# A change to a kernel

A Trainium2 kernel in raw Bass. Each change is traced through the code before it is run; then its result is given, and at the end why.

## The inputs

From the reference program:

~~~python
kernel_name = 'mk_seq_preln_d1_jaxref_r8_788ef5'
~~~

The reference program's inputs, by name, type and shape:

~~~text
L0_attn_x: float32 [16, 256, 256]
L0_attn_wq: float32 [256, 256]
L0_attn_wk: float32 [256, 256]
L0_attn_wv: float32 [256, 256]
L0_attn_wo: float32 [256, 256]
L0_ffn_gate_cp: float32 [2033]
L0_ffn_up_cp: float32 [2033]
L0_ffn_down_cp: float32 [2033]
~~~

## The kernel

This version passes the check below. Parts that the changes do not touch are left out, as marked.

~~~python
from contextlib import ExitStack
import numpy as np
import concourse.bass as bass
from concourse import mybir
F32 = mybir.dt.float32
F32R = mybir.dt.float32r
BF16 = mybir.dt.bfloat16
ALU = mybir.AluOpType
ACT = mybir.ActivationFunctionType
AX = mybir.AxisListType
B, S, D = 16, 256, 256
H, DH = 16, 16
INTER = 1024
WINDOW = 32
AHEAD = WINDOW // 2
EPS = 1e-5
SCALE = DH ** -0.5
NEG = -1e30
SEQS = 2
T = SEQS * S
TURNS = B // SEQS
TT = T // 128
KB = D // 128
IB = INTER // 128
NP = H // 2
NG = H // 4
J1 = 128 - AHEAD
W1 = S - J1
STACK = 64
MROW = 3 * DH
COMPRESSION = 128.9
NW = INTER * D
NC = max(16, int(NW / COMPRESSION))
NI = NC - 1
def spline_grid():
    t = np.linspace(0.0, NC - 1.0, NW, dtype=np.float64)
    i = np.clip(np.floor(t).astype(np.int64), 0, NC - 2)
    f = (t - i).astype(np.float32)
    first = np.searchsorted(i, np.arange(NI))
    return i, f, first, np.append(first[1:], NW) - first
GRID_I, GRID_F, FIRST, COUNT = spline_grid()
LEN = int(COUNT.min())
GI = -(-NI // 128)
assert COUNT.max() == LEN + 1
def fraction_table():
    table = np.zeros((GI * 128, LEN + 1), np.float32)
    for i in range(NI):
        table[i, :COUNT[i]] = GRID_F[FIRST[i]:FIRST[i] + COUNT[i]]
    return np.ascontiguousarray(table.reshape(GI, 128, LEN + 1).transpose(1, 0, 2)).reshape(128, -1)
def spline_runs():
    runs, i = [], 0
    while i < NI:
        n = 1
        while i + n < NI and (i + n) % 128 and FIRST[i + n] - FIRST[i] == LEN * n:
            n += 1
        runs.append((i, n))
        i += n
    return runs
N_S = SEQS * NP * 2
N_G = SEQS * NG
S1_AHEAD = 5
NORM = [("ln1a", 0), ("ln1b", 0), ("ln1a", 1), ("ln1b", 1)]
FRONT = ([("zt", 0), ("zt", 1)]
         + [("qk", i) for i in range(4)] + [("load", s) for s in range(SEQS)]
         + [("s1", i) for i in range(2 * S1_AHEAD)])
LATE = [("ot", 2), ("ot", 3), ("on", 1), ("ln2b", 0), ("xr", 1), ("wo", 2), ("wo", 3), ("z2", 0),
        ("ln2a", 1), ("ln2b", 1), ("z2", 1)]
def order(back, front, norm, early=()):
    early = dict(early)
    def chosen(*steps):
        out = []
        for name in " ".join(steps).split():
            what = name.rstrip("0123456789")
            step = (what.rstrip("_"), int(name[len(what):]))
            if step in LATE or step[0] in ("gua", "gu", "ic", "dna", "dn"):
                there = back
            elif step[0] in ("x", "ln1a", "ln1b"):
                there = norm
            elif step[0] in ("zt", "qk", "load") or (step[0] == "s1" and step[1] < 2 * S1_AHEAD):
                there = front
            else:
                there = True
            out += ([step] if there else []) + early.get(step, [])
        return out
    def pair(k):
        return f"s1_{2 * k} s1_{2 * k + 1}"
    steps = chosen("xr1 ot2 v0", pair(5), "ot3 v1 ln2b0", pair(6), "on1 v2 v3 zt0 wo2 wo3 zt1", pair(7),
                   "qk0 ln2a1 mt0 qk1 ln2b1 z2_0 qk2 z2_1 qk3 x0")
    steps += chosen("gua0 gu0 gua1 gu1 gua2 gu2 ic0 gua3 gu3 gua4 gu4 ic1 gua5 gu5")
    fill = ["gua6 ic2", "gu6", "gua7", "gu7", "gua8 ic3", "gu8", "gua9 gu9", "av0", "gua10 ic4", "gu10", "gua11 gu11",
            "av1", "gua12 ic5", "gu12", "gua13 gu13", "av2"]
    for h in range(NP):
        steps += chosen(f"sc{h}", fill[2 * h], pair(NP + h), fill[2 * h + 1])
    steps += chosen("mt1 load0 gua14 gu14 ic6 av3 gua15 gu15 ic7")
    fill = ["dna0", "ln1a0", "dna1", "ot0 ln1a1", "dn0 ln1b0", "ot1 ln1b1", "dn1", "av4", "dna2", "on0", "dn2", "av5 xr0", "dna3", "dn3",
            "av6", ""]
    for h in range(NP, 2 * NP):
        steps += chosen(f"sc{h}", fill[2 * (h - NP)])
        if h >= 2 * NP - S1_AHEAD:
            steps += chosen(pair(h - 2 * NP + S1_AHEAD))
        steps += chosen(fill[2 * (h - NP) + 1])
    steps += chosen("load1 wo0 av7 wo1 ln2a0")
    return steps + early.get("end", [])
BACK_ONLY = (LATE + [(what, i) for ib in range(IB)
                     for what, i in (("gua", 2 * ib), ("gu", 2 * ib), ("gua", 2 * ib + 1), ("gu", 2 * ib + 1), ("ic", ib))]
             + [(what, j) for j in range(TT) for what in ("dna", "dn")])
def at(turn, each, n):
    t, off = turn
    return t * each + (off * each + n + 1)
def build(nc, x, wqk, wv, wo, points, fractions, ident, identb, upper, out):
    ctx = ExitStack()
    with ctx:
        def sb(name, shape, dt=F32):
            return ctx.enter_context(nc.sbuf_tensor(name, shape, dt))
        def sem(name):
            return ctx.enter_context(nc.semaphore(name))
        qk_scratch = nc.dram_tensor("qk_scratch", (2, SEQS, 2, 2, DH, NP, S), F32, kind="Internal").ap()
        w_scratch = nc.dram_tensor("w_scratch", (3, NW), F32, kind="Internal").ap()
        ID = sb("ID", [128, 128])
        IDB = sb("IDB", [128, 128], BF16)
        UP = sb("UP", [128, 128], BF16)
        WQKh = sb("WQKh", [128, KB, 2 * D], F32R)
        WQKl = sb("WQKl", [128, KB, 2 * D], F32R)
        WV = sb("WV", [128, KB, 2 * D], F32R)
        WO = sb("WO", [128, KB, 2 * D], F32R)
        WGUh = sb("WGUh", [128, 2, KB, INTER], F32R)
        WGUl = sb("WGUl", [128, 2, KB, INTER], F32R)
        WD = sb("WD", [128, IB, 2 * D], F32R)
        X = sb("X", [128, TT, D])
        X1 = sb("X1", [128, TT, D])
        Z = sb("Z", [128, TT, D])
        ST, MV, VE, RSTD = ([sb(f"{n}{i}", [128, TT] + w) for i in range(2)]
                            for n, w in (("ST", [6]), ("MV", [2]), ("VE", []), ("RSTD", [])))
        HALF = sb("HALF", [128, SEQS])
        ZT = sb("ZT", [128, 2, KB, T], F32R)
        YT = sb("YT", [128, 2, KB, T], F32R)
        QKE = sb("QKE", [128, 2, T], F32R)
        QM = sb("QM", [128, NP, 2, T], F32R)
        KS = sb("KS", [128, NP, T], F32R)
        V = sb("V", [128, TT, H, 2, DH])
        M = sb("M", [128, SEQS, 2, H])
        P0 = sb("P0", [128, 2, 4, S])
        P1 = sb("P1", [128, 2, 4, W1])
        OT = sb("OT", [128, NG, S])
        R = sb("R", [128, H])
        VC = sb("VC", [128, D])
        MT = VC[0:H, :]
        QK_OUT = [i.rearrange("p j d -> p (j d)").rearrange("p (a t) -> p a t", a=2).bitcast(F32R)
                  for i in (P0[:, 0, :, :], P0[:, 1, :, :], QKE[:, :, :], X[:, :, :])]
        with ExitStack() as early:
            FR = early.enter_context(nc.sbuf_tensor("FR", [128, GI, LEN + 1], F32))
            SW = early.enter_context(nc.sbuf_tensor("SW", [128, 3, GI, LEN + 1], F32))
            CP = early.enter_context(nc.sbuf_tensor("CP", [128, 3, 4, GI], F32))
            CO = early.enter_context(nc.sbuf_tensor("CO", [128, 3, 3, GI], F32))
            CT = early.enter_context(nc.sbuf_tensor("CT", [128, 3, GI], F32))
        WN = SW[:, :, :, :].rearrange("p m g s -> p (m g s)")[:, 0:3 * 2 * INTER].rearrange(
            "p (m c) -> p m c", m=3)
        GU = sb("GU", [128, 2, T])
        IN = sb("IN", [128, IB, 2, T], F32R)
        RAW = P0[:, :, :, :].rearrange("p a b c -> p (a b c)")
        bank = [ctx.enter_context(nc.psum_tensor(f"bank{i}", [128, 512], F32)) for i in range(8)]
        S_BANK = bank[0:2]
        AV_BANK = bank[2]
        TURN_BANK = bank[3]
        LIN_BANK = bank[4:8]
        TURN_KT = TURN_BANK[:].rearrange("p (k t) -> p k t", k=KB)
        const_loaded, raw_loaded, points_loaded, w_stored, wn_loaded = map(sem, (
            "const_loaded", "raw_loaded", "points_loaded", "w_stored", "wn_loaded"))
        x_loaded = sem("x_loaded")
        xr_loaded, m_loaded, y_stored, qm_loaded, ks_loaded, zero_loaded = (
            [sem(f"{n}{s}") for s in range(SEQS)]
            for n in ("xr_loaded", "m_loaded", "y_stored", "qm_loaded", "ks_loaded", "zero_loaded"))
        qk_stored = [sem(f"qk_stored{n}") for n in range(4)]
        filled, raw_high, raw_low, coef_done, affine_done, cubic_done, spline_done, wt_done, wt_high, wt_low = map(
            sem, ("filled", "raw_high", "raw_low", "coef_done", "affine_done", "cubic_done", "spline_done",
                  "wt_done", "wt_high", "wt_low"))
        z_turned, qk_done, v_prod, s1_done, mt_turned, st_done, av_done, o_turned, on_turned, wo_prod = map(sem, (
            "z_turned", "qk_done", "v_prod", "s1_done", "mt_turned", "st_done", "av_done", "o_turned",
            "on_turned", "wo_prod"))
        z2_turned, gu_prod, dn_prod = map(sem, ("z2_turned", "gu_prod", "dn_prod"))
        z_high, qk_high, v_half, exp_done, ot_done, on_high, z2_high, tanh_done, in_high = map(
            sem, ("z_high", "qk_high", "v_half", "exp_done", "ot_done", "on_high", "z2_high",
                  "tanh_done", "in_high"))
        step_done, z_low, qk_split, v_done, max_done, mt_done, o_done, on_low, x1_done, z2_low = map(sem, (
            "step_done", "z_low", "qk_split", "v_done", "max_done", "mt_done", "o_done", "on_low", "x1_done",
            "z2_low"))
        gate_done, up_done, y_done, bn_on = map(sem, ("gate_done", "up_done", "y_done", "bn_on"))
        var_done, rstd_done, rows_done = ([sem(f"{n}{i}") for i in range(2)] for n in ("var", "rstd", "rows"))
        sel_done, in_low, pool_on = map(sem, ("sel_done", "in_low", "pool_on"))
        loop_sems = [x_loaded,
                     z_turned, qk_done, v_prod, s1_done, mt_turned, st_done, av_done, o_turned, on_turned,
                     wo_prod, z2_turned, gu_prod, dn_prod, z_high, qk_high, v_half, exp_done, ot_done, on_high,
                     z2_high, tanh_done, in_high, step_done, z_low, qk_split, v_done,
                     max_done, mt_done, o_done, on_low, x1_done, z2_low, gate_done, up_done, y_done, sel_done,
                     in_low] + var_done + rstd_done + rows_done + xr_loaded + m_loaded + y_stored + qk_stored
        loop_sems += qm_loaded + ks_loaded + zero_loaded
        DMA = 16
        N_QS, N_QM, N_ZERO, N_M = 2 * SEQS * DMA, 4 * DMA, 2 * DMA, 2 * DMA
        runs = spline_runs()
        extra = [int(i) for i in np.nonzero(COUNT == LEN + 1)[0]]
        W_PIECES = [(i, n, 0, LEN) for i, n in runs] + [(i, 1, LEN, 1) for i in extra]
        W_CHUNK = 6
        N_CHUNKS = -(-len(W_PIECES) // W_CHUNK)
        stores = [("ws", i) for i in range(N_CHUNKS)]
        EARLY = {("v", 3): [("sd", 2), ("sb", 2)], ("mt", 0): stores[0:1],
                 ("sc", 1): stores[1:2], ("sc", 3): stores[2:3], ("sc", 5): stores[3:4], ("sc", 6): stores[4:5],
                 ("sc", 8): stores[5:6], ("sc", 9): stores[6:7], ("sc", 10): stores[7:] + [("wl", 0)],
                 "end": [("wt", u) for u in range(12)]}
        LOADS = [("raw", 0)] + NORM
        STARTUP = (FRONT + [("x", 0)] + NORM
                   + [("co", 0), ("sa", 0), ("sa", 1), ("sa", 2), ("sd", 0), ("sb", 0), ("sd", 1), ("sb", 1)])
        FIRST_TURN = order(False, True, True, EARLY)
        MIDDLE_TURN = order(True, True, True)
        LAST_FRONT = order(True, True, False)
        LAST_TURN = order(True, False, False)
        def values(tile, h):
            return V[:, tile, h, :, :].rearrange("p a c -> p (a c)")
        def spline_bank(u):
            b = LIN_BANK[u % 4][:, :]
            return b if u < 8 else b.rearrange("p (a n) -> p a n", a=2)
        def spline_part(u, part):
            if u < 8:
                m, kb, half = u // 4, u // 2 % 2, u % 2
                return (WGUh, WGUl)[part][:, m, kb, half * 512:(half + 1) * 512]
            ib = 2 * (u - 8)
            return WD[:, ib:ib + 2, part * D:(part + 1) * D]
        def seq(buf, part, s):
            return buf[:, part, :, s * S:(s + 1) * S]
        def raw(i, n):
            return RAW[:, i * KB * D:(i + n) * KB * D].rearrange("p (k c) -> p k c", k=KB)
        def run(eng, turn):
            turn(LOADS, None, None, None, (0, 0))
            turn(STARTUP, None, None, (0, 0), (0, 1))
            turn(FIRST_TURN, None, (0, 0), (0, 1), (0, 2))
            with eng.Fori(1, TURNS - 2) as t:
                turn(MIDDLE_TURN, (t, -1), (t, 0), (t, 1), (t, 2))
            turn(LAST_FRONT, (TURNS - 3, 0), (TURNS - 2, 0), (TURNS - 1, 0), None)
            turn(LAST_TURN, (TURNS - 2, 0), (TURNS - 1, 0), None, None)
            turn(BACK_ONLY, (TURNS - 1, 0), None, None, None)
        block = ctx.enter_context(nc.Block())
        @block.sync
        def _(sp):
            def rows_of(dram, turn, s=None):
                t, off = turn
                first, n = (0, T) if s is None else (s * S, S)
                if isinstance(t, int):
                    a = (t + off) * T + first
                    v = dram[a:a + n, :]
                else:
                    v = dram[bass.ds(t * T + (off * T + first), n), :]
                return v.rearrange("(j p) d -> p j d", p=128)
            def turn(steps, b, m, f, g):
                for what, n in steps:
                    c = b if (what, n) in LATE else m
                    if what == "raw":
                        sp.dma_start(X[:], rows_of(x, (0, 0))).then_inc(x_loaded, DMA)
                        for dst, src in ((ID, ident), (IDB, identb), (UP, upper)):
                            sp.dma_start(dst[:], src).then_inc(const_loaded, DMA)
                        for i, k, w in ((0, 2, wqk), (2, 1, wv), (3, 1, wo)):
                            sp.dma_start(raw(i, k), w.rearrange("(k p) c -> p k c", p=128)).then_inc(raw_loaded, DMA)
                        sp.dma_start(CP[:], points.rearrange("p (m k g) -> p m k g", m=3, k=4)).then_inc(points_loaded, DMA)
                        sp.dma_start(FR[:], fractions.rearrange("p (g s) -> p g s", g=GI)).then_inc(points_loaded, DMA)
                    elif what == "x":
                        sp.wait_ge(qk_stored[3], at(g, N_QS, 0))
                        sp.dma_start(X[:], rows_of(x, g)).then_inc(x_loaded, DMA)
                    elif what == "mt":
                        sp.wait_ge(mt_done, at(m, SEQS, n + 1))
                        for a in range(2):
                            r = STACK * a + MROW
                            sp.dma_start(QM[r:r + 1, :, a, n * S:(n + 1) * S].bitcast(F32),
                                         MT[a * NP:(a + 1) * NP, :]).then_inc(m_loaded[n], DMA)
                    elif what == "qk":
                        sp.wait_ge(qk_split, at(f, 4, n + 1))
                        w, half = divmod(n, 2)
                        for s in range(SEQS):
                            for part in range(2):
                                sp.dma_start(qk_scratch[w, s, part, :, :, half * 4:half * 4 + 4, :].rearrange(
                                    "a d p t -> p (a d) t"), QK_OUT[n][:, part, s * S:(s + 1) * S].bitcast(F32)
                                ).then_inc(qk_stored[n], DMA)
                    elif what == "load":
                        if m is not None:
                            sp.wait_ge(st_done, at(m, N_S, (n + 1) * 2 * NP))
                        else:
                            sp.wait_ge(filled, 3)
                        tokens = slice(n * S, (n + 1) * S)
                        for a in range(2):
                            r, z = STACK * a + MROW, STACK * (1 - a)
                            sp.dma_start(QM[r:r + 1, :, a, tokens].bitcast(F32),
                                         QM[z:z + 1, :, a, tokens].bitcast(F32)).then_inc(zero_loaded[n], DMA)
                        if n == 0:
                            for i in range(4):
                                sp.wait_ge(qk_stored[i], at(f, N_QS, N_QS))
                        for a in range(2):
                            r = STACK * a
                            q, k = qk_scratch[0, n, :, a], qk_scratch[1, n, :, a]
                            sp.dma_start(QM[r:r + 2 * DH, :, a, tokens].bitcast(F32), q).then_inc(qm_loaded[n], DMA)
                            sp.dma_start(QM[r + 2 * DH:r + 3 * DH, :, a, tokens].bitcast(F32), q[0]).then_inc(qm_loaded[n], DMA)
                            sp.dma_start(KS[r:r + DH, :, tokens].bitcast(F32), k[0]).then_inc(ks_loaded[n], DMA)
                            sp.dma_start(KS[r + DH:r + 3 * DH, :, tokens].bitcast(F32), k).then_inc(ks_loaded[n], DMA)
                    elif what == "dn" and n % 2:
                        s = n // 2
                        sp.wait_ge(y_done, at(b, TT, n + 1))
                        sp.dma_start(rows_of(out, b, s), X1[:, 2 * s:2 * s + 2, :]).then_inc(y_stored[s], DMA)
                    elif what == "xr":
                        if n == 1:
                            sp.wait_ge(y_stored[n], at(c, DMA, 0))
                        elif b is not None:
                            sp.wait_ge(y_stored[n], at(b, DMA, DMA))
                        sp.dma_start(X1[:, 2 * n:2 * n + 2, :], rows_of(x, c, n)).then_inc(xr_loaded[n], DMA)
                    elif what == "ws":
                        if n == 0:
                            sp.wait_ge(spline_done, 3)
                        for i, k, a, w in W_PIECES[n * W_CHUNK:(n + 1) * W_CHUNK]:
                            column, p = divmod(i, 128)
                            c = int(FIRST[i]) + a
                            sp.dma_start(w_scratch[:, c:c + k * w].rearrange("m (p s) -> p m s", s=w),
                                         SW[p:p + k, :, column, a:a + w], allow_slow_non_contiguous=w == 1).then_inc(w_stored, DMA)
                    elif what == "wl":
                        sp.wait_ge(w_stored, DMA * len(W_PIECES))
                        for i, w in enumerate((D, D, INTER)):
                            sp.dma_start(WN[:, i, :].rearrange("p (o c) -> p o c", c=w),
                                         w_scratch[i, :].rearrange("(o p c) -> p o c", p=128, c=w)).then_inc(wn_loaded, DMA)
            for i in loop_sems:
                sp.sem_inc(i, 1)
            run(sp, turn)
            for s in range(SEQS):
                sp.wait_ge(y_stored[s], 1 + DMA * TURNS)
        @block.gpsimd
        def _(pool):
            nc.gpsimd.memset(HALF[:], -0.5).then_inc(filled, 1)
            nc.gpsimd.memset(QM[:].bitcast(F32), 0.0).then_inc(filled, 1)
            pool.wait_ge(filled, 2)
            nc.gpsimd.memset(KS[32:64, :, :].bitcast(F32), 1.0).then_inc(filled, 1)
            pool.wait_ge(filled, 3)
            nc.gpsimd.memset(KS[96:128, :, :].bitcast(F32), 1.0).then_inc(filled, 1)
            pool.wait_ge(filled, 4)
            nc.gpsimd.memset(V[:, :, :, 1, :], 1.0).then_inc(filled, 1)
            def turn(steps, b, m, f, g):
                for what, n in steps:
                    c = b if (what, n) in LATE else m
                    if what in ("ln1a", "ln2a"):
                        i, own = (0, g) if what == "ln1a" else (1, c)
                        j = slice(2 * n, 2 * n + 2)
                        pool.wait_ge(var_done[i], at(own, SEQS, n + 1))
                        nc.gpsimd.tensor_tensor(RSTD[i][:, j], VE[i][:, j], HALF[:], ALU.pow).then_inc(rstd_done[i], 1)
                    elif what == "sc" and n % 2:
                        k = n // 2 % 2
                        pool.wait_ge(exp_done, at(m, N_S, 2 * (n + 1)))
                        pool.sem_inc(pool_on, 1)
                        nc.gpsimd.affine_select(out=P0[:, k, :, 0:J1], in_=P0[:, k, :, 0:J1], pattern=[[0, 4], [1, J1]],
                                                compare_op=ALU.is_ge, fill=0.0, base=AHEAD,
                                                channel_multiplier=-1).then_inc(sel_done, 1)
                        nc.gpsimd.affine_select(out=P1[:, k, :, 0:128], in_=P1[:, k, :, 0:128], pattern=[[0, 4], [1, 128]],
                                                compare_op=ALU.is_ge, fill=0.0, base=J1 + AHEAD - 128,
                                                channel_multiplier=-1).then_inc(sel_done, 1)
                    elif what == "ic":
                        pool.wait_ge(in_high, at(b, IB, n + 1))
                        nc.gpsimd.tensor_tensor(IN[:, n, 1, :], GU[:, n % 2, :], IN[:, n, 0, :].bitcast(F32),
                                                ALU.subtract).then_inc(in_low, 1)
            run(pool, turn)
        @block.scalar
        def _(act):
            copy = lambda dst, src: nc.scalar.activation(dst, src, ACT.Copy)
            def turn(steps, b, m, f, g):
                for what, n in steps:
                    c = b if (what, n) in LATE else m
                    if what == "raw":
                        act.wait_ge(raw_loaded, 3 * DMA)
                        copy(WQKh[:], raw(0, 2)).then_inc(raw_high, 1)
                        copy(WV[:, :, 0:D], raw(2, 1)).then_inc(raw_high, 1)
                        copy(WO[:, :, 0:D], raw(3, 1)).then_inc(raw_high, 1)
                    elif what == "sa":
                        if n == 0:
                            act.wait_ge(points_loaded, 2 * DMA)
                            act.wait_ge(coef_done, 8)
                        for k in range(GI):
                            i = nc.scalar.activation(SW[:, n, k, :], FR[:, k, :], ACT.Identity,
                                                     bias=CO[:, n, 1, k:k + 1], scale=CO[:, n, 2, k:k + 1])
                        i.then_inc(affine_done, 1)
                    elif what == "sb":
                        act.wait_ge(cubic_done, 2 * n + 2)
                        for k in range(GI):
                            p = CP[:, n, 1, k:k + 1] if n < 2 else CT[:, n, k:k + 1]
                            i = nc.scalar.activation(SW[:, n, k, :], SW[:, n, k, :], ACT.Identity, bias=p,
                                                     scale=0.5 if n < 2 else 0.25)
                        i.then_inc(spline_done, 1)
                    elif what == "wt":
                        act.wait_ge(wt_done, n + 1)
                        copy(spline_part(n, 0), spline_bank(n)).then_inc(wt_high, 1)
                    elif what == "zt":
# ... lines 391 to 393 left out
                        copy(seq(ZT, 0, n), TURN_KT).then_inc(z_high, 1)
                    elif what == "qk":
                        act.wait_ge(qk_done, at(f, 4, n + 1))
                        if n == 2:
# ... lines 398 to 446 left out
        def _(dve):
# ... lines 448 to 451 left out
            def low(dst, src, high):
                return tt(dst, src, high.bitcast(F32), ALU.subtract)
            def turn(steps, b, m, f, g):
                whole = steps is not MIDDLE_TURN
                step = [0]
                def own(i):
                    step[0] += 1
                    i.then_inc(step_done, 1)
                    if whole:
                        dve.wait_ge(step_done, 1 + base[0] + step[0])
                    else:
                        dve.wait_ge(step_done, f[0] * N_STEP + (1 + base[0] - N_STEP + step[0]))
                def coef(i):
                    coefs[0] += 1
                    i.then_inc(coef_done, 1)
                    dve.wait_ge(coef_done, coefs[0])
                def cubic(i):
                    cubics[0] += 1
                    i.then_inc(cubic_done, 1)
                    dve.wait_ge(cubic_done, cubics[0])
                def residual(j, done):
                    own(tt(X1[:, j, :], X1[:, j, :], LIN_BANK[j][:, D:2 * D], ALU.add))
                    tt(X1[:, j, :], X1[:, j, :], LIN_BANK[j][:, 0:D], ALU.add).then_inc(done, 1)
                for what, n in steps:
                    c = b if (what, n) in LATE else m
                    if what == "raw":
                        dve.wait_ge(raw_high, 3)
                        low(WQKl[:], raw(0, 2), WQKh[:]).then_inc(raw_low, 1)
                        low(WV[:, :, D:2 * D], raw(2, 1), WV[:, :, 0:D]).then_inc(raw_low, 1)
                        low(WO[:, :, D:2 * D], raw(3, 1), WO[:, :, 0:D]).then_inc(raw_low, 1)
                    elif what == "co":
                        dve.wait_ge(points_loaded, 2 * DMA)
                        p0, p1, p2, p3 = (CP[:, :, i, :] for i in range(4))
                        a1, a2, a3 = (CO[:, :, i, :] for i in range(3))
                        coef(tt(a1, p2, p0, ALU.subtract))
# ... lines 487 to 492 left out
                        coef(ts(CT[:], p1, 0.5, None, ALU.mult))
                    elif what == "sd":
                        dve.wait_ge(affine_done, n + 1)
                        cubic(tt(SW[:, n], SW[:, n], FR[:], ALU.mult))
                        for k in range(GI):
                            i = stt(out=SW[:, n, k, :], in0=SW[:, n, k, :], scalar=CO[:, n, 0, k:k + 1],
                                    in1=FR[:, k, :], op0=ALU.add, op1=ALU.mult)
                        cubic(i)
                    elif what == "wt":
                        dve.wait_ge(wt_high, n + 1)
                        low(spline_part(n, 1), spline_bank(n), spline_part(n, 0)).then_inc(wt_low, 1)
                    elif what in ("ln1a", "ln2a"):
                        i, src = (0, X) if what == "ln1a" else (1, X1)
                        if what == "ln1a":
                            if n == 0:
                                dve.wait_ge(x_loaded, at(g, DMA, DMA))
                        else:
                            dve.wait_ge(x1_done, at(c, TT, 2 * n + 2))
                        js = (2 * n, 2 * n + 1)
                        for j in js:
# ... lines 513 to 529 left out
                    elif what == "qk":
                        dve.wait_ge(qk_high, at(f, 4, n + 1))
                        low(QK_OUT[n][:, 1, :], LIN_BANK[n][:], QK_OUT[n][:, 0, :]).then_inc(qk_split, 1)
                    elif what == "v":
                        dve.wait_ge(v_half, at(m, TT, n + 1))
# ... lines 535 to 564 left out
                    elif what == "wo":
                        if n % 2 == 0:
                            dve.wait_ge(xr_loaded[n // 2], at(c, DMA, DMA))
                        dve.wait_ge(wo_prod, at(c, TT, n + 1))
                        residual(n, x1_done)
# ... lines 570 to 582 left out
                    elif what == "dn":
                        dve.wait_ge(dn_prod, at(b, TT, n + 1))
                        if n == 0:
                            dve.wait_ge(x1_done, at(b, TT, TT))
                        residual(n, y_done)
                if whole:
# ... lines 589 to 593 left out
            N_STEP = 2 * SEQS + 2 * SEQS + TT + TT + TT
            run(dve, turn)
        @block.tensor
        def _(pe):
            mm = nc.tensor.matmul
            turn_to = nc.tensor.transpose
            def turn_rows(src, s, done):
                for k in range(KB):
                    for it in range(2):
                        i = turn_to(TURN_BANK[:, k * S + it * 128:k * S + (it + 1) * 128],
                                    src[:, 2 * s + it, k * 128:(k + 1) * 128], ID[:])
                i.then_inc(done, 1)
            def columns(b, part, wh, wl, act, done):
                for kb in part:
                    mm(b[:], wh[:, kb], act[:, 0, kb, :], start=kb == 0, stop=False)
                    mm(b[:], wh[:, kb], act[:, 1, kb, :], start=False, stop=False)
                    i = mm(b[:], wl[:, kb], act[:, 0, kb, :], start=False, stop=kb == KB - 1)
                if part[-1] == KB - 1:
                    i.then_inc(done, 1)
            def rows(b, blocks, part, act, w, done=None):
                for k in part:
                    if k < blocks - 1:
                        mm(b[:], act(k, 0), w[:, k, :], start=k == 0, stop=False, skip_group_check=True)
                    mm(b[:, 0:D], act(k, 1), w[:, k, 0:D], start=False, stop=False, skip_group_check=True)
                if part[-1] == blocks - 1:
                    mm(b[:], act(k, 0), w[:, k, :], start=False, stop=True, skip_group_check=True).then_inc(done, 1)
            def turn(steps, b, m, f, g):
                for what, n in steps:
                    c = b if (what, n) in LATE else m
                    if what == "raw":
                        pe.wait_ge(const_loaded, 3 * DMA)
                    elif what == "zt":
                        pe.wait_ge(rows_done[0], at(f, TT, 2 * n + 2))
# ... lines 627 to 633 left out
                    elif what == "qk":
# ... lines 635 to 637 left out
                        if n >= 2 and b is not None:
                            pe.wait_ge(x1_done, at(b, TT, n + 1))
                        elif m is not None and n == 0:
                            pe.wait_ge(v_done, at(m, TT, TT))
                        cols = slice(n * 128, (n + 1) * 128)
                        columns(LIN_BANK[n], range(KB), WQKh[:, :, cols], WQKl[:, :, cols], ZT, qk_done)
                    elif what == "v":
                        if b is None:
                            pe.wait_ge(qk_split, at(m, 4, (n + 2) % 4 + 1))
                        elif n == 0:
                            pe.wait_ge(x1_done, at(b, TT, 2))
                        rows(LIN_BANK[(n + 2) % 4], KB, range(KB), lambda k, part: ZT[:, part, k, n * 128:(n + 1) * 128], WV, v_prod)
                    elif what == "s1":
# ... lines 651 to 658 left out
                        if n < 2 * S1_AHEAD and m is not None:
                            pe.wait_ge(exp_done, at(m, N_S, N_S - 2 * S1_AHEAD + n + 1))
                        elif 2 <= n < 2 * NP:
                            pe.wait_ge(max_done, at(own_turn, N_S, n - 1))
# ... lines 663 to 685 left out
                    elif what == "sc":
# ... lines 687 to 689 left out
                        for jt in range(2):
# ... lines 691 to 694 left out
                            elif f is not None and n > 2 * NP - S1_AHEAD:
                                pe.wait_ge(max_done, at(f, N_S, u - 1 - N_S + 2 * S1_AHEAD))
                            else:
                                pe.wait_ge(exp_done, at(m, N_S, u - 1))
                            mm(S_BANK[jt][:, 0:2 * w], KS[:, p, s * S + jt * 128:s * S + jt * 128 + 128],
                               QM[:, p, :, s * S + (S - w):s * S + S], start=True, stop=True).then_inc(st_done, 1)
                    elif what == "av":
                        if n == 0:
                            pe.wait_ge(filled, 5)
                            pe.wait_ge(v_done, at(m, TT, TT))
                        pe.wait_ge(sel_done, at(m, 2 * N_G, 2 * n + 2))
# ... lines 706 to 727 left out
                    elif what == "wo":
                        if n % 2 == 0:
                            pe.wait_ge(on_low, at(c, SEQS, n // 2 + 1))
                        if n >= 2 and m is not None:
                            pe.wait_ge(v_done, at(m, TT, n - 1))
                        elif n >= 2:
                            pe.wait_ge(y_done, at((c[0] - 1, c[1]), TT, n + 1))
                        elif b is not None:
                            pe.wait_ge(y_done, at(b, TT, n + 1))
                        else:
                            pe.wait_ge(qk_split, at(f, 4, n + 1))
                        rows(LIN_BANK[n], KB, range(KB), lambda k, part: YT[:, part, k, n * 128:(n + 1) * 128], WO, wo_prod)
                    elif what == "z2":
                        pe.wait_ge(rows_done[1], at(c, TT, 2 * n + 2))
                        if n == 0 and m is not None:
                            pe.wait_ge(mt_done, at(m, SEQS, 1))
                        elif n == 0:
                            pe.wait_ge(on_low, at(c, SEQS, SEQS))
                        else:
                            pe.wait_ge(z2_low, at(c, SEQS, 1))
                        turn_rows(Z, n, z2_turned)
                    elif what in ("gua", "gu"):
                        if n == 0:
                            pe.wait_ge(z2_low, at(b, SEQS, SEQS))
                        if what == "gua" and n >= 4:
                            pe.wait_ge((gate_done, up_done)[n % 2], at(b, IB, n // 2 - 1))
                        elif what == "gua" and f is not None:
                            pe.wait_ge(qk_split, at(f, 4, n + 1))
                        elif what == "gua" and n == 0:
                            pe.wait_ge(x1_done, at(b, TT, TT))
                            if m is not None:
                                pe.wait_ge(v_done, at(m, TT, TT))
                        cols = slice(n // 2 * 128, (n // 2 + 1) * 128)
# ... lines 761 to 764 left out
                            pe.wait_ge((gate_done, up_done)[n % 2], at(b, IB, IB - 1 + n // 2))
                        if n == 0:
                            pe.wait_ge(in_low, at(b, IB, IB // 2 if what == "dna" else IB))
                        rows(LIN_BANK[n], IB, range(IB // 2) if what == "dna" else range(IB // 2, IB),
                             lambda k, part: IN[:, k, part, n * 128:(n + 1) * 128], WD, dn_prod)
                    elif what == "wt":
                        if n == 0:
                            pe.wait_ge(wn_loaded, 3 * DMA)
                            pe.wait_ge(qk_split, at(f, 4, 4))
                            pe.wait_ge(x1_done, at(m, TT, 2))
                        elif n >= 4:
                            pe.wait_ge(wt_low, n - 3)
                        for q in range(4):
                            if n < 8:
                                w, kb, ob = n // 4, n // 2 % 2, n % 2 * 4 + q
                                src = WN[:, w, ob * D + kb * 128:ob * D + kb * 128 + 128]
                            else:
                                ib, hb = 2 * (n - 8) + q // 2, q % 2
                                src = WN[:, 2, hb * INTER + ib * 128:hb * INTER + ib * 128 + 128]
                            i = turn_to(LIN_BANK[n % 4][:, q * 128:(q + 1) * 128], src, ID[:])
                        i.then_inc(wt_done, 1)
                        if n == 11:
                            pe.wait_ge(wt_low, 12)
            run(pe, turn)
def kernel(L0_attn_x, L0_attn_wq, L0_attn_wk, L0_attn_wv, L0_attn_wo, L0_ffn_gate_cp, L0_ffn_up_cp,
           L0_ffn_down_cp):
    import ml_dtypes
    import concourse.bacc as bacc
    from concourse.bass_utils import run_bass_kernel_spmd
    def windows(cp):
        cp = np.asarray(cp)
        at = np.clip(np.arange(GI * 128)[None, :] + np.arange(-1, 3)[:, None], 0, NC - 1)
        return cp[at].reshape(4, GI, 128)
    points = np.stack([windows(c) for c in (L0_ffn_gate_cp, L0_ffn_up_cp, L0_ffn_down_cp)])
    arrays = {
        "x": np.asarray(L0_attn_x).reshape(B * S, D),
        "wqk": np.concatenate([np.asarray(L0_attn_wq).T, np.asarray(L0_attn_wk).T], axis=1),
        "wv": np.asarray(L0_attn_wv).T,
        "wo": np.asarray(L0_attn_wo).T,
        "points": points.transpose(3, 0, 1, 2).reshape(128, -1),
        "fractions": fraction_table(),
        "ident": np.eye(128, dtype=np.float32),
        "identb": np.eye(128, dtype=ml_dtypes.bfloat16),
        "upper": (np.triu(np.ones((128, 128)), 1) * NEG).astype(ml_dtypes.bfloat16),
    }
    arrays = {k: np.ascontiguousarray(v) for k, v in arrays.items()}
    nc = bacc.Bacc("TRN2", target_bir_lowering=False, num_devices=1)
    args = [nc.dram_tensor(k, v.shape, mybir.dt.from_np(v.dtype), kind="ExternalInput").ap()
            for k, v in arrays.items()]
    out = nc.dram_tensor("out", (B * S, D), F32, kind="ExternalOutput").ap()
    build(nc, *args, out)
    r = run_bass_kernel_spmd(nc, [arrays], core_ids=[0])
    return r.results[0]["out"].reshape(B, S, D)
~~~

## The check

Each version is built for the chip and then run in the instruction-level simulator with its race detector on. The run must end, and the outputs must be finite and agree with the reference within bounds. A version can fail by a data race, a semaphore race, a deadlock, NaN or inf, wrong values, a read of memory that it has not written, or a refusal by the build. The simulator fills memory that was never written with NaN and refuses most reads of bytes that still belong to an earlier tile.

## Change 1, to the kernel above

~~~diff
--- before.py
+++ after.py
@@ -61,8 +61,7 @@
 S1_AHEAD = 5
 NORM = [("ln1a", 0), ("ln1b", 0), ("ln1a", 1), ("ln1b", 1)]
 FRONT = ([("zt", 0), ("zt", 1)]
-         + [("qk", i) for i in range(4)] + [("load", s) for s in range(SEQS)]
-         + [("s1", i) for i in range(2 * S1_AHEAD)])
+         + [("qk", i) for i in range(4)] + [("load", s) for s in range(SEQS)])
 LATE = [("ot", 2), ("ot", 3), ("on", 1), ("ln2b", 0), ("xr", 1), ("wo", 2), ("wo", 3), ("z2", 0),
         ("ln2a", 1), ("ln2b", 1), ("z2", 1)]
 def order(back, front, norm, early=()):
@@ -201,14 +200,15 @@
         W_PIECES = [(i, n, 0, LEN) for i, n in runs] + [(i, 1, LEN, 1) for i in extra]
         W_CHUNK = 6
         N_CHUNKS = -(-len(W_PIECES) // W_CHUNK)
+        POOL_CHUNKS = (1, 3, 5)
         stores = [("ws", i) for i in range(N_CHUNKS)]
-        EARLY = {("v", 3): [("sd", 2), ("sb", 2)], ("mt", 0): stores[0:1],
-                 ("sc", 1): stores[1:2], ("sc", 3): stores[2:3], ("sc", 5): stores[3:4], ("sc", 6): stores[4:5],
-                 ("sc", 8): stores[5:6], ("sc", 9): stores[6:7], ("sc", 10): stores[7:] + [("wl", 0)],
-                 "end": [("wt", u) for u in range(12)]}
+        first = [("s1", i) for i in range(2 * S1_AHEAD)]
         LOADS = [("raw", 0)] + NORM
-        STARTUP = (FRONT + [("x", 0)] + NORM
-                   + [("co", 0), ("sa", 0), ("sa", 1), ("sa", 2), ("sd", 0), ("sb", 0), ("sd", 1), ("sb", 1)])
+        STARTUP = (FRONT[:2] + [("fill", 0), ("split", 0)] + FRONT[2:] + [("x", 0), ("co", 0), ("sa", 0), ("sa", 1), ("sd", 0), ("sd", 1)]
+                   + first + [("sa", 2), ("sb", 0), ("sd", 2)] + NORM)
+        EARLY = {("v", 3): [("sb", 1)], ("qk", 3): [("sb", 2)], "end": [("wt", u) for u in range(12)]}
+        EARLY.update({("sc", h): [stores[h]] for h in range(N_CHUNKS)})
+        EARLY["sc", 9] = [("wl", 0)]
         FIRST_TURN = order(False, True, True, EARLY)
         MIDDLE_TURN = order(True, True, True)
         LAST_FRONT = order(True, True, False)
@@ -238,6 +238,12 @@
             turn(LAST_TURN, (TURNS - 2, 0), (TURNS - 1, 0), None, None)
             turn(BACK_ONLY, (TURNS - 1, 0), None, None, None)
         block = ctx.enter_context(nc.Block())
+        def store(queue, n):
+            for i, k, a, w in W_PIECES[n * W_CHUNK:(n + 1) * W_CHUNK]:
+                column, p = divmod(i, 128)
+                c = int(FIRST[i]) + a
+                queue.dma_start(w_scratch[:, c:c + k * w].rearrange("m (p s) -> p m s", s=w),
+                             SW[p:p + k, :, column, a:a + w], allow_slow_non_contiguous=w == 1).then_inc(w_stored, DMA)
         @block.sync
         def _(sp):
             def rows_of(dram, turn, s=None):
@@ -307,14 +313,9 @@
                         elif b is not None:
                             sp.wait_ge(y_stored[n], at(b, DMA, DMA))
                         sp.dma_start(X1[:, 2 * n:2 * n + 2, :], rows_of(x, c, n)).then_inc(xr_loaded[n], DMA)
-                    elif what == "ws":
-                        if n == 0:
-                            sp.wait_ge(spline_done, 3)
-                        for i, k, a, w in W_PIECES[n * W_CHUNK:(n + 1) * W_CHUNK]:
-                            column, p = divmod(i, 128)
-                            c = int(FIRST[i]) + a
-                            sp.dma_start(w_scratch[:, c:c + k * w].rearrange("m (p s) -> p m s", s=w),
-                                         SW[p:p + k, :, column, a:a + w], allow_slow_non_contiguous=w == 1).then_inc(w_stored, DMA)
+                    elif what == "ws" and n not in POOL_CHUNKS:
+                        sp.wait_ge(spline_done, 3)
+                        store(sp, n)
                     elif what == "wl":
                         sp.wait_ge(w_stored, DMA * len(W_PIECES))
                         for i, w in enumerate((D, D, INTER)):
@@ -328,13 +329,7 @@
         @block.gpsimd
         def _(pool):
             nc.gpsimd.memset(HALF[:], -0.5).then_inc(filled, 1)
-            nc.gpsimd.memset(QM[:].bitcast(F32), 0.0).then_inc(filled, 1)
-            pool.wait_ge(filled, 2)
-            nc.gpsimd.memset(KS[32:64, :, :].bitcast(F32), 1.0).then_inc(filled, 1)
-            pool.wait_ge(filled, 3)
-            nc.gpsimd.memset(KS[96:128, :, :].bitcast(F32), 1.0).then_inc(filled, 1)
-            pool.wait_ge(filled, 4)
-            nc.gpsimd.memset(V[:, :, :, 1, :], 1.0).then_inc(filled, 1)
+            pool.wait_ge(filled, 1)
             def turn(steps, b, m, f, g):
                 for what, n in steps:
                     c = b if (what, n) in LATE else m
@@ -353,6 +348,17 @@
                         nc.gpsimd.affine_select(out=P1[:, k, :, 0:128], in_=P1[:, k, :, 0:128], pattern=[[0, 4], [1, 128]],
                                                 compare_op=ALU.is_ge, fill=0.0, base=J1 + AHEAD - 128,
                                                 channel_multiplier=-1).then_inc(sel_done, 1)
+                    elif what == "fill":
+                        nc.gpsimd.memset(QM[:].bitcast(F32), 0.0).then_inc(filled, 1)
+                        pool.wait_ge(filled, 2)
+                        nc.gpsimd.memset(KS[32:64, :, :].bitcast(F32), 1.0).then_inc(filled, 1)
+                        pool.wait_ge(filled, 3)
+                        nc.gpsimd.memset(KS[96:128, :, :].bitcast(F32), 1.0).then_inc(filled, 1)
+                        pool.wait_ge(filled, 4)
+                        nc.gpsimd.memset(V[:, :, :, 1, :], 1.0).then_inc(filled, 1)
+                    elif what == "ws" and n in POOL_CHUNKS:
+                        pool.wait_ge(spline_done, 3)
+                        store(pool, n)
                     elif what == "ic":
                         pool.wait_ge(in_high, at(b, IB, n + 1))
                         nc.gpsimd.tensor_tensor(IN[:, n, 1, :], GU[:, n % 2, :], IN[:, n, 0, :].bitcast(F32),
@@ -364,7 +370,7 @@
             def turn(steps, b, m, f, g):
                 for what, n in steps:
                     c = b if (what, n) in LATE else m
-                    if what == "raw":
+                    if what == "split":
                         act.wait_ge(raw_loaded, 3 * DMA)
                         copy(WQKh[:], raw(0, 2)).then_inc(raw_high, 1)
                         copy(WV[:, :, 0:D], raw(2, 1)).then_inc(raw_high, 1)
@@ -474,7 +480,7 @@
                     tt(X1[:, j, :], X1[:, j, :], LIN_BANK[j][:, 0:D], ALU.add).then_inc(done, 1)
                 for what, n in steps:
                     c = b if (what, n) in LATE else m
-                    if what == "raw":
+                    if what == "split":
                         dve.wait_ge(raw_high, 3)
                         low(WQKl[:], raw(0, 2), WQKh[:]).then_inc(raw_low, 1)
                         low(WV[:, :, D:2 * D], raw(2, 1), WV[:, :, 0:D]).then_inc(raw_low, 1)
~~~

### Trace

1. The hunks in order.
   - FRONT loses the ten `s1` steps.
   - POOL_CHUNKS, `first`, STARTUP and EARLY are rewritten. New steps `fill` and `split` stand after the two `zt` steps. `sb` 1 and 2 move, stores go at `sc` 0 to N_CHUNKS-1, and `wl` goes at `sc` 9.
   - A helper `store(queue, n)` reads SW, writes w_scratch and increments w_stored.
   - sync issues only chunks outside (1, 3, 5), each after `spline_done` 3.
   - gpsimd keeps the HALF memset in its prologue. The QM, KS and V memsets (filled 2 to 5) move to `fill`, and gpsimd also issues chunks 1, 3 and 5.
   - scalar and vector run the raw high/low split at `split` instead of `raw`.

2. Piece count: does `EARLY["sc", 9]` overwrite a store? NW = 262144, NC = int(2033.7) = 2033, NI = 2032, GI = 16.
   - The step gives FIRST[i] = 129i + ceil(15i/2032). LEN is 129, and there are 262144 - 2032*129 = 16 intervals of 130.
   - Those intervals are i = 0, fourteen interior ones (135, 270, ...), and 2031. Runs break after the first fifteen (1, 136, 271, ..., 1897) and at fifteen multiples of 128 with no coincidence, so there are 31 runs.
   - Pieces are 31 + 16 = 47, and N_CHUNKS = 8. Stores take `sc` 0 to 7, and `sc` 9 is free. No store is lost.

3. The spline chain. On vector: co, sd0, sd1, the s1 work, sd2. On scalar: sa0, sa1, sa2, sb0, then sb1 after `v` 3 and sb2 after `qk` 3.
   - `sd` n waits `affine_done` n+1, so sd2 needs sa2. sa2 sits before sb0 on scalar and waits on nothing from sd2.
   - sb0 waits `cubic_done` 2, sb1 waits 4 and sb2 waits 6. Vector issues sd0, sd1, sd2 in that order, so the counts identify the right m. No cycle appears.

4. Stores and reload. Both queues wait `spline_done` 3. Scalar increments it three times, the last at sb2, which precedes `sc` 0 in FIRST_TURN.
   - The pieces write disjoint columns of w_scratch.
   - `wl` overwrites SW through WN only after `w_stored` reaches 16*47, the full total, so partial counts from two queues cannot pass it. A plain copy from the gpsimd queue is legal. Cleared.

5. Does `split` leave reads of RAW unprotected? RAW is P0; QK_OUT[0] is P0[:, 0] (raw 0 and 1) and QK_OUT[1] is P0[:, 1] (raw 2 and 3).
   - Scalar's own copies finish with `raw_high`, which vector awaits before its `low` reads. Vector's `low` reads of raw(2) and raw(3) finish with `raw_low`.
   - `split` now follows `zt` on vector, so `z_low` no longer covers these reads. The tensor `qk` entry lines and part of the scalar `qk` step are left out, so whether a `raw_low` wait stands there is not visible. This stays open.

6. `fill`: the readers and writers of QM and KS. The new gpsimd order is: HALF memset, wait filled 1, LOADS' `ln1a` 0 and 1 (rstd_done), then in STARTUP QM (filled 2), KS[32:64] (3), KS[96:128] (4), V (5).
   - sync's first `load` has m None and runs `sp.wait_ge(filled, 3)`. That covers QM and KS[32:64], so the row copies within QM and the loads of QM are ordered.

7. Which KS rows does `load` write? With a = 0, r = 0: KS[0:16] and KS[16:48], meeting the memset of rows 32 to 47, covered by filled 3. With a = 1, r = 64: KS[64:80] and `KS[r + DH:r + 3 * DH, :, tokens]` = KS[80:112].
   - Rows 96 to 111 are also written by `memset(KS[96:128, :, :]...)`, which increments filled to 4. The wait of 3 does not cover it. gpsimd waits for 3 before that memset even starts, so value 3 releases sync while the memset is still to come.

8. Is there another path from that memset to the load? Before the change there was one.
   - All memsets preceded LOADS' `ln1a` on the gpsimd queue, which is strict FIFO by the Trainium skill's PSUM page; its GPSIMD page limits that, since cores keep no barrier between them, but each instruction's completion covers all eight cores and each core runs its own share in order. So `rstd_done` from `ln1a` came after the KS memset.
   - From there rows_done, zt, qk_done, qk_split and qk_stored led to the load's four `sp.wait_ge(qk_stored[i], ...)`.

9. After the change that path starts too early. The first load takes f = (0, 0), whose `ln1a` ran in LOADS, before `fill`. The `ln1a` after `fill` belongs to g = (0, 1) at the end of STARTUP, which does not feed this load's `zt` or `qk`.
   - `split` waits raw_loaded and raw_high, neither fed by the memsets. Among printed lines the only wait for filled above 3 outside gpsimd is `pe.wait_ge(filled, 5)` in `av`, well after the load.
   - So the DMA into KS[96:112] and the gpsimd memset of the same bytes are unordered. In time the DMA likely comes later, so values may be right, but no semaphore enforces it.

10. The other moved memset: V[:, :, :, 1, :] is disjoint from half 0 that `v` would fill, and its reader `av` waits filled 5. HALF is ready for `ln1a` through filled 1. Both close.

11. Weighing: the counts, spline chain and split stores hold. The RAW reuse cannot be settled from printed lines. The certain defect is KS[96:112], where `filled` 3 is one short and the `rstd_done` chain that used to cover it now begins before the memset. The forecast is a reported data race at the first `load`, ahead of any wrong value.

Verdict before the run: it fails with a data race (chance of passing: 8 in 100).

### Result

The version failed with a data race.

~~~text
RaceCondition: Single-core race (core 0)
WRITE(KS) without proper synchronization with prior op WRITE(KS) which is Pool instruction #11, but this WRITE is only synchronized with Pool instructions through #10. The current op is SDMA packets on HWDGE queue of SP (qSPDynamicHW) engines 0,1 (#34 on engine 0).
Prior Instruction I-485 :  PL Memset wait:S[filled]>=3 out=[dt.float32@KS_set+393216:[[4096, 32], [1, 4096]]] mode=Const constant=1065353216  update:S[filled]++1
Current Instruction I-155 :  SP DMACopy out=[dt.float32@KS_set+327680:[[4096, 32], [512, 8], [1, 256]]] in=[dt.float32@qk_scratch_set+294912:[[65536, 2], [256, 128], [1, 256]]] queue=qSPDynamicHW mode=Copy oob_is_err=True cce_op=AluOpType.bypass single_packet=False ant_dge_precooked=False  update:S[ks_loaded0]+=16
Prior Instruction Traceback:
  File
~~~

## Trying a fix

Steps 7 to 9 found this. I-485 starts at 393216 = 96*4096, the KS[96:128] memset. I-155 starts at 327680 = 80*4096, the load into rows 80 to 111. Sync is ordered only through Pool #10, so its wait must count `filled` 4.

~~~diff
--- before.py
+++ after.py
@@ -288,5 +288,5 @@
                             sp.wait_ge(st_done, at(m, N_S, (n + 1) * 2 * NP))
                         else:
-                            sp.wait_ge(filled, 3)
+                            sp.wait_ge(filled, 4)
                         tokens = slice(n * S, (n + 1) * S)
                         for a in range(2):
~~~

Value 4 comes with completion of the KS[96:128] memset, so both startup loads follow every KS and QM fill. The fifth increment follows Pool's own wait for 4, so it does not race with the new wait. No cycle appears, since `fill` waits on nothing from `load`. The run had passed the P0 writes of `qk` before this report, which speaks against the open RAW fault. The remaining risk is a later fault in the split stores or moved `s1` steps. Chance of passing: 85 in 100.

The patched version stopped with an error in the simulator.

~~~text
RuntimeError: Attempt to update semaphore #103 w_stored in software dma but it must start at 0 and instead its value is 48
~~~

### A second try, on top of the first

The KS fault is gone: the run passed the first `load` and met a fault that it had hidden. The message says that a software DMA finds `w_stored` at 48, not 0. `store` uses that semaphore for both queues. At chunk 1 `store(pool, n)` first issues from gpsimd, while chunk 0 on sync has already raised it; 48 is three completions of 16. The Trainium skill's page on DMA asks for a dedicated semaphore that is 0 at the first DMA use. The shared increment in `store` sets this off. A repair can give gpsimd its own semaphore and have `wl` wait for both totals. Chunks 1, 3 and 5 hold 18 of 47 pieces, leaving 29 to sync. No other printed semaphore is shared between the two queues' DMAs.

~~~diff
--- before.py
+++ after.py
@@ -167,4 +167,5 @@
             "const_loaded", "raw_loaded", "points_loaded", "w_stored", "wn_loaded"))
         x_loaded = sem("x_loaded")
+        pool_stored = sem("pool_stored")
         xr_loaded, m_loaded, y_stored, qm_loaded, ks_loaded, zero_loaded = (
             [sem(f"{n}{s}") for s in range(SEQS)]
@@ -202,4 +203,5 @@
         N_CHUNKS = -(-len(W_PIECES) // W_CHUNK)
         POOL_CHUNKS = (1, 3, 5)
+        N_POOL = sum(len(W_PIECES[n * W_CHUNK:(n + 1) * W_CHUNK]) for n in POOL_CHUNKS)
         stores = [("ws", i) for i in range(N_CHUNKS)]
         first = [("s1", i) for i in range(2 * S1_AHEAD)]
@@ -239,10 +241,10 @@
             turn(BACK_ONLY, (TURNS - 1, 0), None, None, None)
         block = ctx.enter_context(nc.Block())
-        def store(queue, n):
+        def store(queue, n, done):
             for i, k, a, w in W_PIECES[n * W_CHUNK:(n + 1) * W_CHUNK]:
                 column, p = divmod(i, 128)
                 c = int(FIRST[i]) + a
                 queue.dma_start(w_scratch[:, c:c + k * w].rearrange("m (p s) -> p m s", s=w),
-                             SW[p:p + k, :, column, a:a + w], allow_slow_non_contiguous=w == 1).then_inc(w_stored, DMA)
+                             SW[p:p + k, :, column, a:a + w], allow_slow_non_contiguous=w == 1).then_inc(done, DMA)
         @block.sync
         def _(sp):
@@ -316,7 +318,8 @@
                     elif what == "ws" and n not in POOL_CHUNKS:
                         sp.wait_ge(spline_done, 3)
-                        store(sp, n)
+                        store(sp, n, w_stored)
                     elif what == "wl":
-                        sp.wait_ge(w_stored, DMA * len(W_PIECES))
+                        sp.wait_ge(w_stored, DMA * (len(W_PIECES) - N_POOL))
+                        sp.wait_ge(pool_stored, DMA * N_POOL)
                         for i, w in enumerate((D, D, INTER)):
                             sp.dma_start(WN[:, i, :].rearrange("p (o c) -> p o c", c=w),
@@ -359,5 +362,5 @@
                     elif what == "ws" and n in POOL_CHUNKS:
                         pool.wait_ge(spline_done, 3)
-                        store(pool, n)
+                        store(pool, n, pool_stored)
                     elif what == "ic":
                         pool.wait_ge(in_high, at(b, IB, n + 1))
~~~

`pool_stored` starts at 0, is outside `loop_sems`, and only gpsimd DMAs raise it. Waits for 464 and 288 are the full totals of 29 and 18 pieces, so `wl` still follows every read of SW and write of w_scratch. Pool's stores stand at `sc` 1, 3 and 5, ahead of `wl` at `sc` 9, and wait on nothing from `wl`, so no cycle appears. One more semaphore is used. The descriptor ring and later moved steps remain untested. Chance of passing: 85 in 100.

The patched version passed the check.

The pass confirms both repairs: `filled` 4 covers the KS[96:128] memset, and `pool_stored` separates the stores. The patched version was not run on a chip. No overlap of the two queues' stores is given up; one semaphore is added. In the second try, "48 is three completions of 16" is not shown: on the SP queue one DMA's increments may arrive in parts, so 48 can mix finished and unfinished stores.

## Why change 1 failed

Two rules decide the case. From the code and the message: the count that `load` awaits has to include every memset whose bytes it writes, unless another path orders that memset first. Before the change such a path stood: all fills preceded LOADS, and `pool.wait_ge(filled, 4)` came before the `ln1a` whose `rstd_done` led, likely through left-out lines, to the `qk_stored` waits.

From the second message and the Trainium skill's DMA page: a semaphore raised by gpsimd's software DMAs has to be 0 at its first such use. Before the change every store was issued by sync, so `w_stored` met no software DMA. The full total at `wl` guards the reload of SW, but not this starting value.

On a chip nothing orders the KS writes of the failing version either, and the Trainium skill's architecture page calls unsynced access to the same memory a real hazard; whether the ones land last there was not run.

The trace in hindsight. Steps 7 to 9 decided the first fault: rows 96 to 111, `filled` 3 against 4, and the old path through LOADS' `ln1a` cut off. Step 2's counts, 31 runs, 16 single pieces, 47 in all and 8 chunks, recount correctly. Step 4 was right that partial counts cannot pass the full total, but its "Cleared" was wrong: it missed that gpsimd would first use `w_stored` after sync had raised it, and step 11 repeated that the split stores hold. Step 8 reaches a true order by FIFO and per-core order; the printed `pool.wait_ge(filled, 4)` after the KS[96:128] memset secured it as well. Its link from `rstd_done` to `zt` and `qk` rests on left-out lines. Step 5 was left open; the patched version ran the same `split` and passed, so the check found no race there, though the lines that order it are not shown.

To carry over. When a block of memsets moves later on its queue, list each consumer's partition range against the count it awaits; a wait one short may have been covered only by a path that began after the old position. When DMAs are split between a hardware queue and gpsimd, give gpsimd's a semaphore of their own that starts at 0, and wait for both totals.
